# Two-layer graph network with Fourier-domain convolution, message passing and GRU update

A Trainium2 kernel in Tile, and a series of changes to it. Each change is traced through the code, then its result is given.

The kernel processes 64 graphs of 256 nodes and 256 features in four groups of 16. For each graph `layer0` normalises the adjacency, applies a linear map and a layer norm, and `layer1` computes a pointwise convolution, messages, a distance-weighted aggregation and the forward transform into `V` or, for graphs run ahead, into `V2`, from where it is copied to `V`. After a group, TensorE multiplies the frequencies in `V` by weights streamed from `ud`, VectorE runs the inverse transform into `xc_d`, and `gru` forms the gates from seven block products and writes `out`. The stages are Python generators advanced in turn, so the code order interleaves graphs, group products and gates. Tracked reads and writes give the semaphores between engines, pool slots are reused once their last access is done, and `tc.issue_after` adds ordering edges on one engine.

## The inputs

The reference program's inputs, by name, type and shape:

~~~text
x: float32 [64, 256, 256]
adj: float32 [64, 256, 256]
L0_gnn_W: float32 [256, 256]
L0_gnn_b: float32 [256]
L0_gnn_alpha: float32 [1]
L1_gnn_w_se: float32 [3, 256]
L1_gnn_b_se: float32 [3]
L1_gnn_conv1_w: float32 [256, 256, 1]
L1_gnn_bn1_g: float32 [256]
L1_gnn_bn1_b: float32 [256]
L1_gnn_bn1_m: float32 [256]
L1_gnn_bn1_v: float32 [256]
L1_gnn_conv2_w: float32 [256, 256, 17]
L1_gnn_bn2_g: float32 [256]
L1_gnn_bn2_b: float32 [256]
L1_gnn_bn2_m: float32 [256]
L1_gnn_bn2_v: float32 [256]
L1_gnn_w_msg: float32 [256, 256]
L1_gnn_b_msg: float32 [256]
L1_gnn_w_ih: float32 [768, 512]
L1_gnn_b_ih: float32 [768]
L1_gnn_w_hh: float32 [768, 256]
L1_gnn_b_hh: float32 [768]
~~~

## The kernel

This version passes the check below.

~~~python
import math
from contextlib import ExitStack
import concourse.bass as bass
import concourse.tile as tile
from concourse import mybir
from concourse.masks import make_identity
from concourse._compat import with_exitstack
F32 = mybir.dt.float32
AF = mybir.ActivationFunctionType
ALU = mybir.AluOpType
AX = mybir.AxisListType
P = 128
LN_EPS = 1e-5
BN_EPS = 1e-5
MIN_ALPHA = 1e-10
def bcast_rows(v, n, rows=P):
    return bass.AP(tensor=v.tensor, offset=v.offset, ap=[[0, rows], [1, n]])
@with_exitstack
def kernel_body(
    ctx: ExitStack,
    tc: tile.TileContext,
    x: bass.AP,
    adj: bass.AP,
    w0T: bass.AP,
    b0: bass.AP,
    alpha: bass.AP,
    w_seT: bass.AP,
    b_se: bass.AP,
    conv1T: bass.AP,
    bn1_g: bass.AP,
    bn1_b: bass.AP,
    bn1_m: bass.AP,
    bn1_v: bass.AP,
    conv2T: bass.AP,
    bn2_g: bass.AP,
    bn2_b: bass.AP,
    bn2_m: bass.AP,
    bn2_v: bass.AP,
    w_msgT: bass.AP,
    b_msg: bass.AP,
    w_ihT: bass.AP,
    b_ih: bass.AP,
    w_hhT: bass.AP,
    b_hh: bass.AP,
    out: bass.AP,
):
    nc = tc.nc
    B, N, D = x.shape
    TAPS = conv2T.shape[1]
    PAD = TAPS // 2
    NSE = w_seT.shape[1]
    NCH = N // P
    DCH = D // P
    FL, NT = 48, 32
    GT = N // NT
    RB = 32
    NB = P // RB
    Q = P // GT
    NQ = B // Q
    assert N == 256 and D == 256 and B % Q == 0 and TAPS == FL - NT + 1 and FL == 3 * NT // 2
    const = ctx.enter_context(tc.tile_pool(name="const", bufs=1))
    dram = ctx.enter_context(tc.tile_pool(name="dram", bufs=1, space=bass.MemoryType.DRAM))
    ps = ctx.enter_context(tc.tile_pool(name="ps", bufs=4, space=bass.MemoryType.PSUM))
    psacc = ctx.enter_context(tc.tile_pool(name="psacc", bufs=4, space=bass.MemoryType.PSUM))
    loads = ctx.enter_context(tc.tile_pool(name="loads", bufs=2))
    work = ctx.enter_context(tc.tile_pool(name="work", bufs=2))
    freq = ctx.enter_context(tc.tile_pool(name="freq", bufs=1))
    small = ctx.enter_context(tc.tile_pool(name="small", bufs=4))
    def bank(name):
        return ps.tile([P, 512], F32, tag="bank", name=name)
    def accbank(name):
        return psacc.tile([P, 512], F32, tag="acc", name=name)
    marks = []
    def mark(op, gates=0):
        marks.append((op.ins, gates))
    xin, ain = {}, {}
    order = ExitStack()
    def behind(op):
        order.close()
        order.enter_context(tc.issue_after(op.ins))
    def load(g):
        if g >= B:
            return
        ain[g] = loads.tile([P, NCH, N], F32, name="adj_t")
        nc.sync.dma_start(ain[g], adj[g].rearrange("(c p) m -> p c m", p=P))
        xin[g] = loads.tile([P, NCH, D], F32, name="x_t")
        nc.sync.dma_start(xin[g], x[g].rearrange("(c p) f -> p c f", p=P))
    w0 = const.tile([P, DCH, D], F32)
    b0_t = const.tile([P, D], F32)
    wc1 = const.tile([P, DCH, D + NSE], F32)
    wmsg = const.tile([P, DCH, D], F32)
    alpha_t = const.tile([P, 1], F32)
    vectors = const.tile([16, P], F32, name="bn_in")
    neg_half = const.tile([P, 4], F32)
    nc.vector.memset(neg_half, -0.5)
    load(0)
    nc.scalar.dma_start(alpha_t, bcast_rows(alpha, 1))
    warm = const.tile([P, 4], F32)
    nc.scalar.copy(warm, neg_half)
    for i, a in enumerate((bn1_g, bn2_g, bn1_b, bn2_b, bn1_m, bn2_m, bn1_v, bn2_v)):
        (nc.sync if i % 2 else nc.scalar).dma_start(vectors[2 * i : 2 * i + 2], a.rearrange("(c p) -> c p", p=P))
    nc.scalar.dma_start(w0, w0T.rearrange("(k p) o -> p k o", p=P))
    load(1)
    nc.sync.dma_start(b0_t, bcast_rows(b0, D))
    nc.sync.dma_start(wc1[:, :, :D], conv1T.rearrange("(k p) o -> p k o", p=P))
    nc.sync.dma_start(wc1[:, :, D:], w_seT.rearrange("(k p) o -> p k o", p=P))
    ident = const.tile([P, P], F32)
    make_identity(nc, ident)
    unit, others_only = ident[:, 0:1], const.tile([P, 1], F32, name="others_only")
    nc.vector.tensor_scalar(others_only, unit, -1.0, 1.0, op0=ALU.mult, op1=ALU.add)
    def without_first(w, top, engine):
        engine.tensor_tensor(w, w, top.unsqueeze(1).to_broadcast([P, DCH, top.shape[-1]]), op=ALU.subtract)
    nc.vector.tensor_scalar(alpha_t, alpha_t, MIN_ALPHA, None, op0=ALU.max)
    scols = const.tile([P, NCH, P], F32, name="scols")
    nc.gpsimd.memset(scols, 0.0)
    for c in (NSE, 32 + NSE):
        nc.gpsimd.memset(scols[:, :, c : c + 1], 1.0)
    HALF = 3 * DCH // 2
    HD = D // 2
    GN, GR, GZ, GI = range(4)
    wall = const.tile([P, 7, HALF, 3, HD], F32)
    B11, B21, B22, T1, T2, T3, T4 = range(7)
    bn_t = const.tile([P, D], F32)
    bn2_bias = const.tile([P, DCH], F32)
    def batch_norms(pool):
        scale = pool.tile([P, D], F32, name="scale")
        p = bank("p_bn")
        nc.tensor.transpose(p[:, :16], vectors, ident[:16, :16])
        cols = pool.tile([P, 4, 4], F32, name="bn")
        nc.vector.tensor_copy(cols.rearrange("p i n -> p (i n)"), p[:, :16])
        g, b, m, v = (cols[:, i, :] for i in range(4))
        nc.vector.tensor_scalar(v, v, BN_EPS, None, op0=ALU.add)
        nc.gpsimd.tensor_tensor(v, v, neg_half, op=ALU.pow)
        nc.vector.tensor_mul(g, g, v)
        nc.vector.tensor_mul(m, m, g)
        nc.vector.tensor_sub(b, b, m)
        nc.vector.tensor_copy(bn2_bias, b[:, 2:4])
        ones = pool.tile([P, P], F32, name="ones")
        nc.vector.memset(ones, 1.0)
        rows = [bank("p_norm") for _ in range(2)]
        for i, col in enumerate((g[:, 0:1], g[:, 1:2], b[:, 0:1], b[:, 1:2], g[:, 2:3], g[:, 3:4])):
            diagonal = pool.tile([P, P], F32, name="diagonal", bufs=2)
            nc.vector.tensor_scalar(diagonal, ident, col, None, op0=ALU.mult)
            nc.tensor.matmul(rows[i // 4][:, i % 4 * P : (i % 4 + 1) * P], ones, diagonal, start=True, stop=True)
        nc.scalar.activation(scale, rows[1][:, :D], AF.Copy, scale=2.0 / FL)
        nc.vector.tensor_mul(
            wc1[:, :, :D], wc1[:, :, :D], rows[0][:, :D].unsqueeze(1).to_broadcast([P, DCH, D])
        )
        nc.vector.tensor_copy(wc1[0:1, 0, :D], rows[0][0:1, D:])
        yield scale
    FREQ = tuple(3 * k for k in (-4, 2, -6, 1, 5, -7, -3)) + tuple(3 * k + 1 for k in (*range(8), *range(-8, 0)))
    NF = len(FREQ)
    RE = (1, 4, 6, 8, 9, 10, 11) + tuple(range(16, 32))
    IM = (3, 5, 7, 12, 13, 14, 15) + tuple(range(32, 48))
    NU = NF + 1
    GC = 5
    GW = 52
    NPARTS = 13
    KT = GC * TAPS
    TR = 16
    ud = [dram.tile([NU * GC, GW, D], F32, name=f"ud{i}") for i in range(3)]
    fwd = const.tile([P, GT // 2 + 2, FL], F32)
    DFT_W = {}
    def tables(pool):
        period = pool.tile([1, 25 * FL], F32, name="period")
        for k in range(FL):
            nc.vector.memset(period[:, k::FL], math.cos(2 * math.pi * k / FL))
        def wave(f, sine, n):
            first = 0 if not sine else (3 * FL // 4 if f > 0 else FL // 4)
            return period[:, first : first + abs(f) * (n - 1) + 1 : abs(f)]
        fwd_row = pool.tile([1, FL, FL], F32, name="fwd_row")
        w_row = pool.tile([1, TAPS, 2, NU], F32, name="w_row")
        nc.gpsimd.memset(fwd, 0.0)
        for r in range(2):
            nc.vector.memset(fwd_row[:, :, 2 * r], 1.0)
        nc.vector.memset(fwd_row[:, 1::2, 2], -1.0)
        for n, f in enumerate(FREQ):
            if f < 0 or f % 3 == 0:
                nc.vector.tensor_copy(fwd_row[:, :, RE[n]], wave(f, False, FL))
                nc.vector.tensor_copy(fwd_row[:, :, IM[n]], wave(-f, True, FL))
        parts = fwd_row[:, :, 16:].rearrange("p t (h n) -> p t h n", h=2)
        nc.vector.tensor_copy(parts[:, 0::2, :, :8], parts[:, 0::2, :, 8:])
        nc.vector.tensor_scalar(parts[:, 1::2, :, :8], parts[:, 1::2, :, 8:], -1.0, None, op0=ALU.mult)
        with tc.issue_after(DIAGONAL[0]):
            for r in range(2):
                nc.vector.memset(w_row[:, :, r, NF], (0.5, 1.0)[r])
            nc.vector.memset(w_row[:, 1::2, 1, NF], 0.0)
            for n0, n1 in ((0, 1), (1, 2), (2, 3), (3, 7), (7, NF)):
                nc.vector.tensor_copy(w_row[:, :, 0, n0:n1], fwd_row[:, :TAPS, RE[n0] : RE[n0] + n1 - n0])
            for n0, n1 in ((0, 1), (1, 2), (2, 3), (3, 7), (7, NF)):
                nc.vector.tensor_scalar(
                    w_row[:, :, 1, n0:n1], fwd_row[:, :TAPS, IM[n0] : IM[n0] + n1 - n0], -1.0, None, op0=ALU.mult
                )
        for j in range(GT // 2 + 2):
            first = NT * (j - 1) - PAD
            lo, hi = max(first, 0), min(first + FL, P)
            nc.sync.dma_start(fwd[lo:hi, j, :], fwd_row[:, lo - first : hi - first])
        wt = pool.tile([KT, 2 * NU], F32, name="wt")
        row = w_row.rearrange("p t h n -> p t (h n)")
        for c in range(GC):
            nc.sync.dma_start(wt[c * TR : (c + 1) * TR], row[:, :TR])
        nc.sync.dma_start(wt[GC * TR :], row[:, TR : TR + 1].to_broadcast([1, GC, 2 * NU]))
        mask = pool.tile([KT, GC], F32, name="mask")
        dft_w = DFT_W[0] = pool.tile([KT, 2, NU, GC], F32, name="dft_w")
        nc.vector.tensor_reduce(
            mask, ident[:KT, : GC * TR].rearrange("p (c t) -> p c t", c=GC), AX.X, ALU.add
        )
        nc.vector.tensor_add(mask, mask, ident[:KT, GC * TR : KT])
        nc.vector.tensor_mul(
            dft_w.rearrange("p h n c -> p (h n) c"), wt.unsqueeze(2).to_broadcast([KT, 2 * NU, GC]),
            mask.unsqueeze(1).to_broadcast([KT, 2 * NU, GC]),
        )
    TAPS_OF = {}
    def load_taps(pool, n):
        if n == NPARTS:
            return
        ng = GW // NPARTS
        tp = TAPS_OF[n] = pool.tile([KT, ng, D], F32, name="taps", bufs=2)
        def taps(c, t, count, step):
            channel = min(c * GW + n * ng, D - ng)
            return bass.AP(
                tensor=conv2T.tensor, offset=conv2T.offset + (channel * TAPS + t) * D,
                ap=[[step * D, count], [TAPS * D, ng], [1, D]],
            )
        for c in range(GC):
            nc.sync.dma_start(tp[c * TR : (c + 1) * TR], taps(c, 0, TR, 1))
        nc.sync.dma_start(tp[GC * TR : KT - 1], taps(0, TR, GC - 1, GW * TAPS))
        nc.sync.dma_start(tp[KT - 1 :], taps(GC - 1, TR, 1, 1))
    def weights(pool, n, scale):
        ng = GW // NPARTS
        load_taps(pool, n + 1)
        tp = TAPS_OF.pop(n)
        nc.vector.tensor_mul(tp, tp, scale[:KT].unsqueeze(1).to_broadcast([KT, ng, D]))
        m = NU * GC
        us = [pool.tile([m, ng, D], F32, name=f"u_set{i}", bufs=2) for i in range(4)]
        for i in range(2):
            for j in range(0, ng, 2):
                p = accbank("p_u").rearrange("p (g o) -> p g o", g=2)
                for h in range(2):
                    nc.tensor.matmul(
                        p[:m, h], DFT_W[0][:, i].rearrange("p n c -> p (n c)"), tp[:, j + h], start=True, stop=True
                    )
                nc.scalar.copy(us[i][:, j : j + 2], p[:m])
            if i == 1:
                nc.vector.tensor_sub(us[3], us[1], us[0])
                nc.gpsimd.tensor_tensor(us[2], us[0], us[1], op=ALU.add)
                for d, u in zip(ud, (us[0], us[3], us[2])):
                    nc.gpsimd.dma_start(d[:, n * ng : (n + 1) * ng], u)
            yield
    def layernorm(y, eps=LN_EPS):
        chunks = range(y.shape[1])
        st = small.tile([P, NCH, nc.vector.BN_STATS_DIM], F32, name="ln_st")
        mv = small.tile([P, NCH, nc.vector.BN_AGGR_DIM], F32, name="ln_mv")
        rs = small.tile([P, NCH], F32, name="ln_rs")
        for c in chunks:
            nc.vector.bn_stats(st[:, c, :], y[:, c, :])
            nc.vector.bn_aggr(mv[:, c, :], st[:, c, :])
        nc.vector.tensor_scalar(rs[:, : len(chunks)], mv[:, : len(chunks), 1], eps, None, op0=ALU.add)
        nc.gpsimd.tensor_tensor(rs[:, : len(chunks)], rs[:, : len(chunks)], neg_half[:, : len(chunks)], op=ALU.pow)
        yield
        mr = small.tile([P, NCH], F32, name="ln_mr")
        nc.vector.scalar_tensor_tensor(mr[:, : len(chunks)], mv[:, : len(chunks), 0], -1.0, rs[:, : len(chunks)], op0=ALU.mult, op1=ALU.mult)
        for c in chunks:
            nc.scalar.activation(
                y[:, c, :], y[:, c, :], AF.Identity, bias=mr[:, c : c + 1], scale=rs[:, c : c + 1]
            )
    xc_d = [dram.tile([Q, N, D], F32, name=f"xc_d{q}") for q in range(NQ)]
    x1_d = [dram.tile([Q, N, D], F32, name=f"x1_d{q}") for q in range(NQ)]
    xn_d = [dram.tile([P, 2 * DCH, N], F32, name=f"xn_d{g}") for g in range(B)]
    XN = {}
    ALONE = set()
    ADJT, X1, X_SCALED, DIAGONAL = {}, {}, {}, {}
    def layer0(g):
        a_t, x_t = ain.pop(g), xin.pop(g)
        adjT = work.tile([P, NCH, 3, P], F32, name="adjT", bufs=3)
        ADJT[g] = adjT
        deg = small.tile([P, NCH], F32, name="deg")
        def degrees():
            for c in range(NCH):
                nc.scalar.activation(
                    adjT[:, c, 0:2, :].rearrange("p n q -> p (n q)"), a_t[:, c, :], AF.Copy,
                    accum_out=deg[:, c : c + 1],
                )
        if g == 1:
            with tc.issue_after(X_SCALED[0]):
                degrees()
        else:
            degrees()
        nc.vector.scalar_tensor_tensor(deg, deg, 0.0, deg, op0=ALU.is_equal, op1=ALU.add)
        dis = small.tile([P, NCH], F32, name="dis")
        nc.gpsimd.tensor_tensor(dis, deg, neg_half[:, :NCH], op=ALU.pow)
        adeg = small.tile([P, NCH], F32, name="adeg")
        nc.vector.tensor_scalar(adeg, deg, alpha_t, None, op0=ALU.mult)
        p = bank("p_adjT").rearrange("p (c n) -> p c n", c=NCH)
        for mc in range(NCH):
            for c in range(NCH):
                nc.tensor.transpose(p[:, mc, c * P : (c + 1) * P], a_t[:, c, mc * P : (mc + 1) * P], ident)
        copied = nc.scalar.copy(adjT[:, :, 0:3:2, :], p.rearrange("p c (n q) -> p c n q", q=P))
        for mc in range(NCH):
            DIAGONAL[g] = nc.vector.scalar_tensor_tensor(
                adjT[:, mc, 1, :], ident, adeg[:, mc : mc + 1], adjT[:, mc, 2 * mc, :],
                op0=ALU.mult, op1=ALU.add,
            ).ins
        x1 = work.tile([P, NCH, D], F32, name="x1")
        X1[g] = x1
        with tc.issue_after(copied.ins) if g < 2 else ExitStack():
            for c in range(NCH):
                X_SCALED[g] = nc.scalar.activation(x1[:, c, :], x_t[:, c, :], AF.Copy, scale=dis[:, c : c + 1]).ins
        nc.gpsimd.tensor_tensor(x_t, x_t, b0_t.unsqueeze(1).to_broadcast([P, NCH, D]), op=ALU.add)
        yield
        hT = work.tile([P, DCH, N], F32, name="hT", bufs=1)
        p = bank("p_hT").rearrange("p (k n) -> p k n", k=DCH)
        for k in range(DCH):
            for mc in range(NCH):
                nc.tensor.matmul(
                    p[:, k, :], x1[:, mc, k * P : (k + 1) * P],
                    adjT[:, mc, 1 - mc : 3 - mc, :].rearrange("p n q -> p (n q)"),
                    start=mc == 0, stop=mc == NCH - 1,
                )
        nc.scalar.copy(hT, p)
        yield
        p = bank("p_out0").rearrange("p (c o) -> p c o", c=NCH)
        for c in range(NCH):
            for k in range(DCH):
                nc.tensor.matmul(
                    p[:, c, :], hT[:, k, c * P : (c + 1) * P], w0[:, k, :], start=k == 0, stop=k == DCH - 1
                )
        for c in range(NCH):
            mark(
                nc.vector.scalar_tensor_tensor(
                    x1[:, c, :], p[:, c, :], dis[:, c : c + 1], x_t[:, c, :], op0=ALU.mult, op1=ALU.add
                )
            )
        yield
        yield from layernorm(x1)
        nc.scalar.dma_start(x1_d[g // Q][g % Q].rearrange("(c p) d -> p c d", p=P), x1)
        yield
    def x1_transposed(g):
        x1 = X1.pop(g)
        xn = XN[g] = work.tile([P, 2 * DCH, N], F32, name="xn")
        p = bank("p_x1T").rearrange("p (k n) -> p k n", k=DCH)
        for k in range(DCH):
            for c in range(NCH):
                nc.tensor.transpose(p[:, k, c * P : (c + 1) * P], x1[:, c, k * P : (k + 1) * P], ident)
        nc.vector.tensor_scalar(xn[:, 0], p[:, 0], others_only, unit, op0=ALU.mult, op1=ALU.add)
        nc.scalar.copy(xn[:, 2 * DCH - 1], p[:, 1])
    def layer1(g, place):
        if g not in XN:
            x1_transposed(g)
        xn, adjT = XN.pop(g), ADJT.pop(g)
        x1T = xn[:, 0 : 2 * DCH : 2 * DCH - 1]
        yield
        h = work.tile([P, NCH, D], F32, name="h", bufs=1)
        cols = scols.rearrange("p c (q r) -> p c q r", r=32)
        for c in range(NCH):
            p = bank("p_conv1")[:, : D + NSE]
            for k in range(DCH):
                nc.tensor.matmul(
                    p, x1T[:, k, c * P : (c + 1) * P], wc1[:, k, :], start=k == 0, stop=k == DCH - 1
                )
            nc.scalar.activation(h[:, c, :], p[:, :D], AF.Relu)
            nc.scalar.copy(cols[:, c, :, :NSE], p[:, D:].unsqueeze(1).to_broadcast([P, 4, NSE]))
        s3 = cols[:, :, 0, :NSE]
        sq3 = small.tile([P, NCH, NSE], F32, name="sq3")
        nc.vector.scalar_tensor_tensor(sq3, s3, -1.0, s3, op0=ALU.mult, op1=ALU.mult)
        nsq = small.tile([P, NCH], F32, name="nsq")
        nc.vector.tensor_reduce(nsq, sq3, AX.X, ALU.add)
        last = nc.vector.tensor_scalar(
            cols[:, :, 2:4, NSE], nsq.unsqueeze(2).to_broadcast([P, NCH, 2]), 0.5, None, op0=ALU.mult
        )
        mark(last)
        mark(last)
        yield
        msg = work.tile([P, NCH, D], F32, name="msg", bufs=1)
        p = bank("p_msg").rearrange("p (c d) -> p c d", c=NCH)
        for c in range(NCH):
            for k in range(DCH):
                nc.tensor.matmul(
                    p[:, c, :], x1T[:, k, c * P : (c + 1) * P], wmsg[:, k, :], start=k == 0, stop=k == DCH - 1
                )
        mark(nc.scalar.activation(msg, p, AF.Relu))
        yield
        mid = GT // 2
        if TILES[0] is not V:
            AWAY.append(place)
        for k in range(DCH):
            p = bank("p_dft")
            for c, t0, t1 in ((0, 0, mid + 1), (1, mid - 1, GT)):
                first = t0 + 1 - c * mid
                nc.tensor.matmul(
                    p[:, t0 * FL : t1 * FL], h[:, c, k * P : (k + 1) * P],
                    fwd[:, first : first + t1 - t0, :].rearrange("p t f -> p (t f)"),
                    start=c == 0, stop=True, skip_group_check=c == 1,
                )
            nc.scalar.copy(
                TILES[0][:, :, k, place * GT : (place + 1) * GT],
                p[:, : GT * FL].rearrange("p (t f) -> p f t", f=FL),
            )
        yield
        p = bank("p_rows")
        for c in range(NCH):
            nc.tensor.transpose(p[:, c * P : (c + 1) * P], scols[:, c, :], ident)
        dl = work.tile([64, N], F32, name="dist_l", bufs=1)
        nc.scalar.copy(dl, p[0:64, :N])
        dr = work.tile([64, N], F32, name="dist_r", bufs=1)
        nc.vector.tensor_copy(dr, p[64:P, :N])
        yield
        aT = work.tile([P, NCH, 2, P], F32, name="aT", bufs=1)
        for c in range(NCH):
            rows = slice(32 * c, 32 * c + 32)
            p = bank("p_dist")[:, :N]
            nc.tensor.matmul(p, dl[rows, c * P : (c + 1) * P], dr[rows, :], start=True, stop=True)
            nc.scalar.activation(aT[:, c].rearrange("p n q -> p (n q)"), p, AF.Exp, bias=nsq[:, c : c + 1], scale=2.0)
        mark(nc.vector.tensor_mul(aT, aT, adjT[:, :, 0:3:2, :]))
        yield
        if g in ALONE:
            x1_transposed(g + 1)
        p = bank("p_nmp").rearrange("p (k n) -> p k n", k=DCH)
        for k in range(DCH):
            for mc in range(NCH):
                nc.tensor.matmul(
                    p[:, k, :], msg[:, mc, k * P : (k + 1) * P], aT[:, mc].rearrange("p n q -> p (n q)"),
                    start=mc == 0, stop=mc == NCH - 1,
                )
        nc.scalar.copy(xn[:, 1 : 1 + DCH], p)
        nc.scalar.dma_start(xn_d[g], xn)
        yield
    VM = freq.tile([P, FL, D], F32, name="VM")
    V, M = VM.rearrange("p f (k q) -> p f k q", k=DCH), VM
    TILES, AWAY = [V], []
    def load_u(n, i):
        u = ustream.tile([P, DCH, D], F32, name="u")
        nc.sync.dma_start(
            u, ud[i][n * GC : (n + 1) * GC].rearrange("c g o -> (c g) o")[:D].rearrange("(k p) o -> p k o", p=P)
        )
        return u
    def product(p, j, v, u):
        for k in range(DCH):
            nc.tensor.matmul(p[:, j * D : (j + 1) * D], v[:, k, :], u[:, k, :], start=k == 0, stop=k == DCH - 1)
    def half(p):
        return p.rearrange("p (j o) -> p j o", j=2)
    PAIRS = [(0,), (1, 2), (3, 4), (5, 6)] + [(7 + i, 15 + i) for i in (0, 4, 1, 5, 2, 6, 3, 7)]
    STEPS = len(PAIRS)
    KBANK = [accbank]
    AB = {}
    def of_pair(T, at, step):
        first, last = at[PAIRS[step][0]], at[PAIRS[step][-1]]
        return T[:, first : last + 1 : max(last - first, 1)]
    def sums(step):
        AB[step] = freq.tile([P, 2, DCH, P], F32, name="ab", bufs=2)
        nc.vector.tensor_add(AB[step][:, : len(PAIRS[step])], of_pair(V, RE, step), of_pair(V, IM, step))
    def products(step):
        ab = AB.pop(step)
        if step + 1 < STEPS:
            sums(step + 1)
        if step == 0:
            p = KBANK[0]("p_real")
            for r in range(2):
                product(p, r, V[:, 2 * r], load_u(NF, r))
            nc.scalar.copy(M[:, 0:3:2, :], half(p))
            sub2(M[:, 0, :], M[:, 2, :])
            yield
        count = len(PAIRS[step])
        re, im = of_pair(M, RE, step), of_pair(M, IM, step)
        p = {}
        for t, v in ((1, of_pair(V, RE, step)), (0, ab), (2, of_pair(V, IM, step))):
            q = KBANK[0](f"p_k{t}")
            for j, n in enumerate(PAIRS[step]):
                product(q, j, v[:, j], load_u(n, t))
            p[t] = half(q)[:, :count]
            if t == 0:
                nc.scalar.copy(re, p[0])
            elif t == 2:
                nc.vector.tensor_add(im, re, p[1])
                nc.vector.tensor_sub(re, re, p[2])
            yield
    def sub2(lo, hi):
        nc.vector.tensor_sub(hi, lo, hi)
        nc.vector.scalar_tensor_tensor(lo, lo, 2.0, hi, op0=ALU.mult, op1=ALU.subtract)
    def add2(lo, hi):
        nc.vector.tensor_add(hi, lo, hi)
        nc.vector.scalar_tensor_tensor(lo, lo, 2.0, hi, op0=ALU.mult, op1=ALU.subtract)
    def blocks(first, by, count=1):
        return bass.AP(
            tensor=M.tensor, offset=M.offset + first * D, ap=[list(M.ap[0]), [by * D, 2], [1, count * D]]
        )
    def four(re, im):
        by = im - re
        sub2(blocks(re, by, 2), blocks(re + 2, by, 2))
        yield
        sub2(blocks(re, by), blocks(re + 1, by))
        yield
        add2(M[:, re + 2, :], M[:, im + 3, :])
        yield
        sub2(M[:, im + 2, :], M[:, re + 3, :])
    stt = nc.vector.scalar_tensor_tensor
    def real_part(t, x, y, angle):
        c, s = math.cos(angle), math.sin(angle)
        if abs(c) >= abs(s):
            stt(t, y, -s / c, x, op0=ALU.mult, op1=ALU.add)
            return c
        stt(t, x, c / s, y, op0=ALU.mult, op1=ALU.subtract)
        return s
    def imaginary_part(t, x, y, angle):
        c, s = math.cos(angle), math.sin(angle)
        if abs(c) >= abs(s):
            stt(t, x, s / c, y, op0=ALU.mult, op1=ALU.add)
            return c
        stt(t, y, c / s, x, op0=ALU.mult, op1=ALU.add)
        return s
    def turned(re, im, angle):
        t = freq.tile([P, 2, D], F32, name="turn", bufs=2)
        x, y = M[:, re, :], M[:, im, :]
        real_part(t[:, int(re > im), :], x, y, angle)
        return imaginary_part(t[:, int(re < im), :], x, y, angle), t
    ORDER = (0, 2, 1, 3, 4, 6, 5, 7)
    def real_transform():
        sub2(M[:, 0:3:2, :], M[:, 1:4:2, :])
        yield
        sub2(M[:, 4:6, :].rearrange("p a o -> p (a o)"), M[:, 6:8, :].rearrange("p a o -> p (a o)"))
        add2(M[:, 6, :], M[:, 7, :])
        r = math.sqrt(0.5)
        for i, by in enumerate((-1.0, 1.0, -r, r)):
            stt(M[:, 4 + i, :], M[:, 4 + i, :], by, M[:, i, :], op0=ALU.mult, op1=ALU.add)
        stt(M[:, 0:4, :], M[:, 0:4, :], 2.0, M[:, 4:8, :], op0=ALU.mult, op1=ALU.subtract)
        yield
        run(four(8, 12))
        yield
        nc.vector.tensor_sub(M[:, 8, :], M[:, 0, :], M[:, 8, :])
        nc.vector.tensor_add(M[:, 12, :], M[:, 4, :], M[:, 12, :])
        for i, x, y in ((1, 9, 13), (2, 10, 14), (3, 15, 11)):
            angle = math.pi * ORDER[i] / 8
            t = freq.tile([P, 2, D], F32, name="turn", bufs=2)
            by = real_part(t[:, 0, :], M[:, x, :], M[:, y, :], angle)
            imaginary_part(t[:, 1, :], M[:, x, :], M[:, y, :], angle)
            stt(M[:, 8 + i, :], t[:, 0, :], -by, M[:, i, :], op0=ALU.mult, op1=ALU.add)
            stt(M[:, 12 + i, :], t[:, 1, :], by, M[:, 4 + i, :], op0=ALU.mult, op1=ALU.add)
            yield
        stt(M[:, 0:8, :], M[:, 0:8, :], 2.0, M[:, 8:16, :], op0=ALU.mult, op1=ALU.subtract)
        yield
    CR, CI = 16, 32
    def complex_begin(step):
        i = PAIRS[step][0] - 7
        sub2(blocks(CR + i, 16), blocks(CR + i + 8, 16))
        yield
        if i >= 4:
            i -= 4
            sub2(blocks(CR + i, 16), blocks(CR + i + 4, 16))
            yield
            add2(M[:, CR + 8 + i, :], M[:, CI + 12 + i, :])
            sub2(M[:, CI + 8 + i, :], M[:, CR + 12 + i, :])
            yield
    def four_turned(re, im, angle):
        by, low = abs(re - im), min(re, im)
        z = [blocks(low + i, by) for i in range(4)]
        c2, t2 = turned(re + 2, im + 2, 2 * angle)
        yield
        stt(z[2], t2, -c2, z[0], op0=ALU.mult, op1=ALU.add)
        stt(z[0], t2, c2, z[0], op0=ALU.mult, op1=ALU.add)
        yield
        c1, t1 = turned(re + 1, im + 1, angle)
        yield
        c3, t3 = turned(re + 3, im + 3, 3 * angle)
        yield
        stt(z[3], t3, -c3 / c1, t1, op0=ALU.mult, op1=ALU.add)
        stt(t1, t3, c3 / c1, t1, op0=ALU.mult, op1=ALU.add)
        yield
        stt(z[1], t1, -c1, z[0], op0=ALU.mult, op1=ALU.add)
        stt(z[0], t1, c1, z[0], op0=ALU.mult, op1=ALU.add)
        yield
        for lo, hi, by in ((re + 2, im + 3, c1), (im + 2, re + 3, -c1)):
            stt(M[:, hi, :], M[:, hi, :], by, M[:, lo, :], op0=ALU.mult, op1=ALU.add)
            stt(M[:, lo, :], M[:, lo, :], 2.0, M[:, hi, :], op0=ALU.mult, op1=ALU.subtract)
            yield
    def output(q, n, re, im):
        plain = M[:, n // 8 * 8 + ORDER.index(n % 8), :]
        x, y = M[:, re, :], M[:, im, :]
        t = freq.tile([P, 2, D], F32, name="turn", bufs=2)
        by = [real_part(t[:, j, :], x, y, 2 * math.pi * (n + 16 * j) / FL) for j in range(2)]
        yield
        low = min(re, im)
        for j in range(2):
            stt(M[:, low + 16 * j, :], t[:, j, :], by[j], plain, op0=ALU.mult, op1=ALU.add)
        nc.sync.dma_start(
            xc_d[q].rearrange("g (t a b) d -> (g t) a b d", a=2, b=16)[:, :, n, :], M[:, low : low + 17 : 16, :]
        )
        yield
    def complex_end(q):
        yield from four(CR, CI)
        yield
        for n, i, exchanged in ((0, 0, 0), (8, 1, 0), (4, 2, 0), (12, 3, 1)):
            yield from output(q, n, (CR, CI)[exchanged] + i, (CI, CR)[exchanged] + i)
        add2(M[:, CR + 4 : CR + 6, :], M[:, CI + 6 : CI + 8, :])
        yield
        sub2(M[:, CI + 4 : CI + 6, :], M[:, CR + 6 : CR + 8, :])
        yield
        for n, re, im, angle in ((2, CR + 4, CI + 4, math.pi / 4), (6, CI + 6, CR + 6, 3 * math.pi / 4)):
            low = min(re, im)
            c, t = turned(re + 1, im + 1, angle)
            yield
            stt(blocks(low + 1, 16), t, -c, blocks(low, 16), op0=ALU.mult, op1=ALU.add)
            stt(blocks(low, 16), t, c, blocks(low, 16), op0=ALU.mult, op1=ALU.add)
            yield
            yield from output(q, n, re, im)
            yield from output(q, n + 8, re + 1, im + 1)
        for n, re, im, angle in ((1, CR + 8, CI + 8, math.pi / 8), (3, CI + 12, CR + 12, 3 * math.pi / 8)):
            yield from four_turned(re, im, angle)
            yield from output(q, n, re, im)
            yield from output(q, n + 8, re + 1, im + 1)
            yield from output(q, n + 4, re + 2, im + 2)
            yield from output(q, n + 12, im + 3, re + 3)
    GATE, CONV, SUMS, OWN = {}, {}, {}, {}
    EARLY = 4
    def in_blocks(g):
        return g % Q < EARLY or g >= B - Q
    def load_conv(g):
        y = xc_d[g // Q][g % Q]
        if in_blocks(g):
            CONV[g] = gate.tile([P, DCH, N // RB, RB], F32, name="xc_blocks", tag="xc_g")
            for b in range(NB):
                nc.sync.dma_start(
                    CONV[g][b * RB : (b + 1) * RB],
                    y.rearrange("(s r) (k b j) -> b r k s j", r=RB, k=DCH, j=RB)[b],
                )
            return
        CONV[g] = gate.tile([P, NCH, D], F32, name="xc_g")
        nc.sync.dma_start(CONV[g], y.rearrange("(c p) d -> p c d", p=P))
    def load_gate(g):
        inputs = GATE[g] = gate.tile([P, 3 * DCH, N], F32, name="inputs")
        nc.sync.dma_start(inputs[:, : 2 * DCH], xn_d[g])
        if in_blocks(g):
            with nc.allow_non_contiguous_dma("one channel"):
                nc.sync.dma_start(inputs[0:1, 0], x1_d[g // Q][g % Q][:, 0:1].rearrange("n d -> d n"))
    def load_x1(g):
        OWN[g] = gate.tile([P, NCH, D], F32, name="x1_g")
        nc.sync.dma_start(OWN[g], x1_d[g // Q][g % Q].rearrange("(c p) d -> p c d", p=P))
    def sent(g):
        if not in_blocks(g):
            residual(g)
    def residual(g):
        nc.gpsimd.dma_start(
            CONV[g], x1_d[g // Q][g % Q].rearrange("(c p) d -> p c d", p=P), accum_op=ALU.add
        )
    def transposed(g):
        inputs = GATE[g]
        xcT = inputs[:, 2 * DCH :]
        if in_blocks(g):
            behind(nc.vector.transpose(xcT.rearrange("p k (s r) -> p k s r", r=RB), CONV.pop(g)))
            nc.gpsimd.tensor_tensor(xcT, xcT, inputs[:, 0 : 2 * DCH : 2 * DCH - 1], op=ALU.add)
            nc.gpsimd.memset(inputs[0:1, 0], 1.0)
            for k in range(DCH):
                nc.scalar.activation(xcT[:, k], xcT[:, k], AF.Relu, bias=bn2_bias[:, k : k + 1])
            return
        xc = CONV.pop(g)
        p = bank("p_xcT").rearrange("p (k n) -> p k n", k=DCH)
        for k in range(DCH):
            for c in range(NCH):
                nc.tensor.transpose(p[:, k, c * P : (c + 1) * P], xc[:, c, k * P : (k + 1) * P], ident)
        for k in range(DCH):
            nc.scalar.activation(xcT[:, k], p[:, k], AF.Relu, bias=bn2_bias[:, k : k + 1])
    def halves(inputs):
        return [inputs[:, i * HALF : (i + 1) * HALF, c * P : (c + 1) * P] for c in range(2) for i in range(2)]
    def input_sums(g, *which):
        A11, A12, A21, A22 = halves(GATE[g])
        S = SUMS.setdefault(g, {})
        for i in which:
            S[i] = gate.tile([P, HALF, P], F32, name=f"sums{i}", bufs=1)
            x, y, op = {
                1: (A21, A22, ALU.add), 2: (S.get(1), A11, ALU.subtract), 3: (A11, A21, ALU.subtract), 4: (A12, S.get(2), ALU.subtract),
            }[i]
            nc.gpsimd.tensor_tensor(S[i], x, y, op=op)
    NORMS = []
    def normed(g, part, y):
        yield from layernorm(y, 4 * LN_EPS)
        nc.scalar.dma_start(out[g].rearrange("(c p) d -> p c d", p=P)[:, part], y)
    def ended():
        while NORMS:
            run(NORMS.pop(0))
    def gru(g):
        following = g % Q + 1 < Q
        inputs, S = GATE.pop(g), SUMS.pop(g)
        G = gate.tile([P, NCH, 2, 4, HD], F32, name="G", bufs=1)
        if following:
            load_gate(g + 1)
        A11, A12, A21, A22 = halves(inputs)
        def product(a, b, p=None):
            first = p is None
            if first:
                p = accbank("p_g")
            for k in range(HALF):
                nc.tensor.matmul(
                    p[:, : 3 * HD] if k == 0 else p[:, HD:], a[:, k], wall[:, b, k].rearrange("p t d -> p (t d)"),
                    start=first and k == 0, stop=True, skip_group_check=not first or k > 0,
                )
            return p
        def quarter(c, h):
            return G[:, c, h].rearrange("p t d -> p (t d)")
        p1 = product(A11, B11)
        first = gate.tile([P, 4 * HD], F32, name="first", bufs=1)
        nc.scalar.copy(first, p1)
        p7 = product(S[3], T3)
        yield
        if following:
            sent(g + 1)
        p6 = product(S[2], T2)
        mark(nc.vector.tensor_add(quarter(0, 1), first, p6), 1)
        nc.vector.tensor_add(quarter(1, 1), quarter(0, 1), p7)
        product(A12, B21, p1)
        nc.scalar.copy(quarter(0, 0), p1)
        yield
        if following:
            transposed(g + 1)
        ended()
        load_x1(g)
        p5 = product(S[1], T1)
        mark(nc.vector.tensor_add(quarter(1, 1), quarter(1, 1), p5), 1)
        product(A22, T4, p7)
        mark(nc.vector.tensor_add(quarter(1, 0), quarter(0, 1), p7), 1)
        if following:
            input_sums(g + 1, 3, 1, 2)
        yield
        product(S[4], B22, p5)
        if following:
            input_sums(g + 1, 4)
        if g % Q + 2 < Q:
            load_conv(g + 2)
        x1 = OWN.pop(g)
        def squashed(c):
            rz = G[:, c, :, GR : GZ + 1, :].rearrange("p h t d -> p h (t d)")
            nc.scalar.activation(rz, rz, AF.Tanh, scale=0.5)
        squashed(1)
        def finished(part):
            both = G[:, part].rearrange("p c h t d -> p (c h) t d")
            chunks = both.shape[1] // 2
            r, z, n, i = (both[:, :, j, :] for j in (GR, GZ, GN, GI))
            nc.vector.scalar_tensor_tensor(n, r, 1.0, n, op0=ALU.add, op1=ALU.mult)
            i4 = i.rearrange("p (c h) d -> p c h d", h=2)
            bias = bn_t.rearrange("p (h d) -> p h d", h=2).unsqueeze(1).to_broadcast([P, chunks, 2, HD])
            nc.vector.tensor_tensor(i4, i4, bias, op=ALU.add)
            nc.vector.scalar_tensor_tensor(i, n, 0.5, i, op0=ALU.mult, op1=ALU.add)
            y = x1[:, part]
            yq = y.rearrange("p c (h d) -> p (c h) d", h=2)
            mark(nc.vector.scalar_tensor_tensor(yq, z, 3.0, yq, op0=ALU.add, op1=ALU.mult), 1)
            nc.scalar.activation(i, i, AF.Tanh)
            nc.vector.scalar_tensor_tensor(i, z, 1.0, i, op0=ALU.subtract, op1=ALU.mult)
            nc.vector.tensor_sub(yq, yq, i)
            NORMS.append(normed(g, part, y))
            next(NORMS[-1])
        if g == B - 1:
            finished(slice(1, 2))
            ended()
        mark(nc.vector.tensor_add(quarter(0, 1), quarter(0, 1), p5), 1)
        squashed(0)
        finished(slice(0, 1 if g == B - 1 else NCH))
        yield
    def merge(main, other, every=1):
        for i, _ in enumerate(main):
            yield
            if i % every == every - 1 and next(other, "end") != "end":
                yield
        yield from other
    def chain(*stages):
        for stage in stages:
            yield from stage
    def take(stage, n):
        for _ in range(n):
            if next(stage, "end") == "end":
                return
            yield
    def both(a, b):
        while [s for s in (a, b) if next(s, "end") != "end"]:
            yield
    def run(stage):
        for _ in stage:
            pass
    def paced(main, other, rate):
        marks.clear()
        due = 0
        for _ in main:
            for i, gates in marks:
                due += rate[gates]
                while due >= 1:
                    due -= 1
                    with tc.issue_after(i):
                        next(other, "end")
            marks.clear()
            yield
    PLACES = (("other",), ("layer0",), (), (), ("layer0",), ("other", "layer0"), ())
    STATS, APPLIED = len(PLACES) - 1, 2
    ENDS = [iter(())]
    def graphs(first, part, others):
        for i in part:
            load(first + i + 3)
            given = {"layer0": layer0(first + i + 2) if first + i + 2 < B else iter(()), "other": others[i]}
            for piece, _ in enumerate(layer1(first + i, i)):
                if piece == APPLIED:
                    run(ENDS.pop())
                    ENDS.append(given["layer0"])
                elif piece == STATS:
                    next(given["layer0"], "end")
                yield
                for name in PLACES[piece]:
                    if next(given[name], "end") != "end":
                        yield
            yield from given["other"]
    with tc.tile_pool(name="setup", bufs=1) as setup:
        load_taps(setup, 0)
        nc.sync.dma_start(wmsg, w_msgT.rearrange("(k p) o -> p k o", p=P))
        top = setup.tile([P, 2 * D + NSE], F32, name="top")
        nc.sync.dma_start(top[:, :D], bcast_rows(conv1T, D))
        nc.sync.dma_start(top[:, D : D + NSE], bcast_rows(w_seT, NSE))
        nc.sync.dma_start(top[:, D + NSE :], bcast_rows(w_msgT, D))
        without_first(wc1, top[:, : D + NSE], nc.gpsimd)
        without_first(wmsg, top[:, D + NSE :], nc.gpsimd)
        nc.gpsimd.dma_start(wc1[0:1, 0, D:], b_se.rearrange("(a d) -> a d", a=1))
        nc.gpsimd.dma_start(wmsg[0:1, 0], b_msg.rearrange("(a d) -> a d", a=1))
        firsts = merge(layer0(0), layer0(1))
        run(take(firsts, 2))
        load(2)
        tables(setup)
        run(firsts)
        scale2 = next(batch_norms(setup))
        def gate_weights():
            for b, i, h in ((B11, 0, 0), (T1, 0, 1), (B21, 1, 0), (B22, 1, 1)):
                at = slice(h * HD, (h + 1) * HD)
                own = w_hhT[i * P : (i + 1) * P].rearrange("p (t d) -> p t d", t=3)
                nc.sync.dma_start(wall[:, b, 0, 0:1], own[:, 2:3, at])
                nc.sync.dma_start(wall[:, b, 0, 1:3], own[:, 0:2, at])
                for k in range(DCH):
                    row = (D if i == 0 else 0) + k * P
                    nc.sync.dma_start(
                        wall[:, b, 1 + k], w_ihT[row : row + P].rearrange("p (t d) -> p t d", t=3)[:, :, at]
                    )
            top = setup.tile([P, 3, 2, HD], F32, name="hh_top", tag="taps", bufs=2)
            nc.sync.dma_start(top.rearrange("p t h d -> p (t h d)"), bcast_rows(w_hhT, 3 * D))
            rows = setup.tile([1, 2, 3, 2, HD], F32, name="gate_bias", tag="taps", bufs=2)
            for i, v in enumerate((b_hh, b_ih)):
                nc.sync.dma_start(rows[:, i].rearrange("p t h d -> p (t h d)"), v.rearrange("(a d) -> a d", a=1))
            nc.sync.dma_start(bn_t, bcast_rows(b_ih[2 * D :], D))
            yield
            for b, i, h in ((B11, 0, 0), (T1, 0, 1), (B21, 1, 0), (B22, 1, 1)):
                with tc.issue_after(marks[-1][0]):
                    w = wall[:, b, 0]
                    nc.vector.tensor_sub(w[:, GR : GZ + 1], w[:, GR : GZ + 1], top[:, 0:2, h])
                    nc.vector.tensor_sub(w[:, GN], w[:, GN], top[:, 2, h])
                    if i == 0:
                        nc.vector.tensor_add(w[0:1, GR : GZ + 1], rows[:, 0, 0:2, h], rows[:, 1, 0:2, h])
                        nc.vector.tensor_copy(w[0:1, GN], rows[:, 0, 2, h])
            yield
            for to, a, b in ((T3, B22, T1), (T1, T1, B11), (T2, B22, T1), (T4, B21, T2)):
                with tc.issue_after(marks[-1][0]):
                    nc.vector.tensor_sub(wall[:, to], wall[:, a], wall[:, b])
                yield
        more_weights = gate_weights()
        others = [weights(setup, i, scale2) for i in range(NPARTS)]
        others += [take(more_weights, i) for i in (1, 3, 2)]
        run(graphs(0, range(Q), others))
    ustream = ctx.enter_context(tc.tile_pool(name="ustream", bufs=6))
    def open_ahead(graphs):
        scope = ExitStack()
        pool = scope.enter_context(tc.tile_pool(name="ahead", bufs=1))
        return scope, graphs, pool.tile([P, FL, DCH, graphs * GT], F32, name="V2")
    def gates(q, part):
        for i in part:
            if i == 0:
                load_conv(q * Q)
                load_gate(q * Q)
                yield
                load_conv(q * Q + 1)
                sent(q * Q)
                yield
                transposed(q * Q)
                yield
                input_sums(q * Q, 3, 1, 2, 4)
                yield
            yield from gru(q * Q + i)
    def nothing():
        return iter(())
    RATES = ((1.2, 0), (1.0, 0.65), (1.0, 0.65), (0, 1.35))
    scope, AHEAD, V2 = open_ahead(12)
    def copies(V2):
        waiting = list(AWAY)
        AWAY.clear()
        TILES[0] = V
        for i in waiting:
            nc.scalar.copy(V[:, :, :, i * GT : (i + 1) * GT], V2[:, :, :, i * GT : (i + 1) * GT])
            yield
    late = nothing()
    for q in range(NQ):
        first = (q + 1) * Q
        more = q + 1 < NQ
        end = chain(complex_end(q), copies(V2) if more else iter(()))
        if more:
            if q:
                others = [take(late, 3 if i % 3 == 0 else 2) for i in range(AHEAD)]
            else:
                others = [nothing() for _ in range(AHEAD)]
                ALONE.update(range(first, first + AHEAD))
            TILES[0] = V2
            begin = graphs(first, range(AHEAD), others)
        KBANK[0] = bank if q else accbank
        sums(0)
        real = real_transform()
        for step in range(STEPS):
            if step < 4:
                run(products(step))
            else:
                run(merge(products(step), take(real, 1)))
                run(complex_begin(step))
            if q:
                run(take(late, (0, 1, 1, 1, 1, 1, 2, 1, 2, 1, 2, 1)[step] if more else step % 2))
            else:
                run(take(begin, 3))
        run(real)
        if not q:
            run(paced(begin, end, RATES[q]))
        elif more:
            run(paced(chain(merge(take(late, 20), take(begin, 6), 3), begin), end, RATES[q]))
        else:
            run(paced(late, end, RATES[q]))
            run(end)
        if more:
            run(late)
            run(end)
            if q == 0:
                scope.close()
                gate = ctx.enter_context(tc.tile_pool(name="gate", bufs=2))
            early = gates(q, range(EARLY))
            others = [take(early, 5 if q == 0 else 2) for _ in range(Q)]
            run(graphs(first, range(AHEAD, Q), others))
            run(early)
            if q == 0:
                scope, AHEAD, V2 = open_ahead(6)
                ctx.enter_context(scope)
            late = gates(q, range(EARLY, Q))
        else:
            run(gates(q, range(Q)))
    ended()
    order.close()
_OUT = ((64, 256, 256), "float32")
def kernel(**inputs):
    import numpy as _np
    import concourse.bacc as _bacc
    import concourse.tile as _tile
    from concourse import mybir as _mybir
    from concourse.bass_utils import run_bass_kernel_spmd as _run
    i = {k: _np.asarray(v) for k, v in inputs.items()}
    given = {
        "x": i["x"],
        "adj": i["adj"],
        "w0T": i["L0_gnn_W"].T,
        "b0": i["L0_gnn_b"],
        "alpha": i["L0_gnn_alpha"],
        "w_seT": i["L1_gnn_w_se"].T,
        "b_se": i["L1_gnn_b_se"],
        "conv1T": i["L1_gnn_conv1_w"][:, :, 0].T,
        "bn1_g": i["L1_gnn_bn1_g"],
        "bn1_b": i["L1_gnn_bn1_b"],
        "bn1_m": i["L1_gnn_bn1_m"],
        "bn1_v": i["L1_gnn_bn1_v"],
        "conv2T": i["L1_gnn_conv2_w"].transpose(1, 2, 0),
        "bn2_g": i["L1_gnn_bn2_g"],
        "bn2_b": i["L1_gnn_bn2_b"],
        "bn2_m": i["L1_gnn_bn2_m"],
        "bn2_v": i["L1_gnn_bn2_v"],
        "w_msgT": i["L1_gnn_w_msg"].T,
        "b_msg": i["L1_gnn_b_msg"],
        "w_ihT": i["L1_gnn_w_ih"].T,
        "b_ih": i["L1_gnn_b_ih"],
        "w_hhT": i["L1_gnn_w_hh"].T,
        "b_hh": i["L1_gnn_b_hh"],
    }
    nc = _bacc.Bacc("TRN2", target_bir_lowering=False, num_devices=1)
    arrays, args = {}, []
    for name, a in given.items():
        a = _np.ascontiguousarray(a)
        arrays[f"in_{name}_dram"] = a
        args.append(nc.dram_tensor(f"in_{name}_dram", a.shape, _mybir.dt.from_np(a.dtype), kind="ExternalInput").ap())
    shape, dtype = _OUT
    args.append(nc.dram_tensor("out_dram", shape, _mybir.dt.from_np(_np.dtype(dtype)), kind="ExternalOutput").ap())
    with _tile.TileContext(nc) as tc:
        kernel_body(tc, *args)
    r = _run(nc, [arrays], core_ids=[0])
    return r.results[0]["out_dram"]
~~~

## The check

Each version is built for the chip and then run in the instruction-level simulator with its race detector on. The run must end, and the outputs must be finite and agree with the reference within bounds. A version can fail by a data race (a PSUM bank conflict among them), a semaphore race, a deadlock, NaN or inf, wrong values, a read of memory that it has not written, or a refusal by the build. The simulator fills memory that was never written with NaN and refuses most reads of bytes that still belong to an earlier tile. Tile gives a tile its slot at its first write; tiles of one tag take their slots in the order in which the code first writes them, while other ready work may be reordered; a deadlock over slots is found when the kernel is built.

## Change 1, to the kernel above

~~~diff
--- before.py
+++ after.py
@@ -91,6 +91,7 @@
     wmsg = const.tile([P, DCH, D], F32)
     alpha_t = const.tile([P, 1], F32)
     vectors = const.tile([16, P], F32, name="bn_in")
+    unused = const.tile([P, N], F32, name="unused")
     neg_half = const.tile([P, 4], F32)
     nc.vector.memset(neg_half, -0.5)
     load(0)
@@ -278,7 +279,7 @@
         def degrees():
             for c in range(NCH):
                 nc.scalar.activation(
-                    adjT[:, c, 0:2, :].rearrange("p n q -> p (n q)"), a_t[:, c, :], AF.Copy,
+                    unused, a_t[:, c, :], AF.Copy,
                     accum_out=deg[:, c : c + 1],
                 )
         if g == 1:
@@ -335,7 +336,7 @@
         yield from layernorm(x1)
         nc.scalar.dma_start(x1_d[g // Q][g % Q].rearrange("(c p) d -> p c d", p=P), x1)
         yield
-    def x1_transposed(g):
+    def x1_transposed(g, alone=False):
         x1 = X1.pop(g)
         xn = XN[g] = work.tile([P, 2 * DCH, N], F32, name="xn")
         p = bank("p_x1T").rearrange("p (k n) -> p k n", k=DCH)
@@ -883,7 +884,8 @@
         AWAY.clear()
         TILES[0] = V
         for i in waiting:
-            nc.scalar.copy(V[:, :, :, i * GT : (i + 1) * GT], V2[:, :, :, i * GT : (i + 1) * GT])
+            copy = nc.vector.tensor_copy if i % 2 else nc.scalar.copy
+            copy(V[:, :, :, i * GT : (i + 1) * GT], V2[:, :, :, i * GT : (i + 1) * GT])
             yield
     late = nothing()
     for q in range(NQ):
~~~

The change sends the discarded output of `degrees` to one shared tile `unused`, adds an unread `alone` parameter to `x1_transposed`, and gives the copies for odd places in `copies` to VectorE. Two things are to be checked: whether all pools still fit in SBUF beside `unused`, and whether `adjT`, now first written by the copy from `p_adjT`, gets its slots without a circular wait.

`unused` is `[P, N]` F32 with N = 256, hence 1024 bytes a partition in `const`. The other lasting tiles take 139 KiB. `setup` brings 66.6 KiB; after it closes, `ustream`, `gate` and the six-graph `V2` bring 12, 36 and 18. With `unused` the peaks are 206.7 and 206.1 KiB, below the 208 KiB usable. Only ScalarE activations write the tile.

`adjT` has `bufs=3`. `graphs` starts `layer0(first + i + 2)` at piece 1 of `layer1(first + i)`, so while graph g runs, g and g+1 hold slots and g+2 asks for the third. That slot belonged to g−1, whose last reader, `nc.vector.tensor_mul(aT, aT, adjT[:, :, 0:3:2, :])`, lies in the completed `layer1` of g−1. The copy from `p_adjT` therefore waits on earlier code alone, and the `issue_after` edges also point backwards, so no circle forms. This copy writes planes 0 and 2 and the `DIAGONAL` instruction writes plane 1; all planes that the matmuls and `tensor_mul` read are written. The odd copies move the same elements from `V2` to the disjoint tile `V`, and their tracked accesses give the waits on VectorE as they did on ScalarE.

Verdict: it passes the check.

Result: the version passed the check.

## Change 2, on top of change 1

~~~diff
--- before.py
+++ after.py
@@ -343,7 +343,10 @@
         for k in range(DCH):
             for c in range(NCH):
                 nc.tensor.transpose(p[:, k, c * P : (c + 1) * P], x1[:, c, k * P : (k + 1) * P], ident)
-        nc.vector.tensor_scalar(xn[:, 0], p[:, 0], others_only, unit, op0=ALU.mult, op1=ALU.add)
+        if alone:
+            nc.scalar.activation(xn[:, 0], p[:, 0], AF.Identity, bias=unit, scale=others_only)
+        else:
+            nc.vector.tensor_scalar(xn[:, 0], p[:, 0], others_only, unit, op0=ALU.mult, op1=ALU.add)
         nc.scalar.copy(xn[:, 2 * DCH - 1], p[:, 1])
     def layer1(g, place):
         if g not in XN:
@@ -404,7 +407,10 @@
         dl = work.tile([64, N], F32, name="dist_l", bufs=1)
         nc.scalar.copy(dl, p[0:64, :N])
         dr = work.tile([64, N], F32, name="dist_r", bufs=1)
-        nc.vector.tensor_copy(dr, p[64:P, :N])
+        if g in ALONE:
+            nc.scalar.copy(dr, p[64:P, :N])
+        else:
+            nc.vector.tensor_copy(dr, p[64:P, :N])
         yield
         aT = work.tile([P, NCH, 2, P], F32, name="aT", bufs=1)
         for c in range(NCH):
@@ -415,7 +421,7 @@
         mark(nc.vector.tensor_mul(aT, aT, adjT[:, :, 0:3:2, :]))
         yield
         if g in ALONE:
-            x1_transposed(g + 1)
+            x1_transposed(g + 1, True)
         p = bank("p_nmp").rearrange("p (k n) -> p k n", k=DCH)
         for k in range(DCH):
             for mc in range(NCH):
~~~

The change moves the copy into `dr` for graphs in `ALONE`, and the write of `xn[:, 0]` when `x1_transposed` is called with `alone` true, from VectorE to ScalarE. Two things are to be checked: whether the activation with `bias=unit` and `scale=others_only` yields the replaced instruction's values, and whether ScalarE may copy PSUM partitions 64 to 127 into `dr` at partitions 0 to 63.

`unit` is column 0 of `ident`: 1 in partition 0, 0 elsewhere. `others_only` is `unit` times −1 plus 1: 0 in partition 0, 1 elsewhere. An activation forms scale times input plus bias, so `AF.Identity` gives 0·p + 1 = 1 in partition 0 and 1·p + 0 = p in the rest, as the multiply and add did. No product or sum here needs rounding. `layernorm` already passes `[P, 1]` bias and scale to `AF.Identity`. The `xn` slot, one of two, comes from graph g−1, whose `nc.scalar.dma_start(xn_d[g], xn)` stands earlier in the code.

`p[64:P, :N]` covers 64 partitions from 64, and `dr` is `[64, N]` from 0. On the Trainium skill's page "SBUF — State Buffer", each operand of ScalarE has its own start address and the instruction one count of active channels, here 64 for both. Row 64+r thus lands in row r, beside `dl`, and `dl[rows, ...]` and `dr[rows, :]` meet on equal partitions. For graphs in `ALONE`, ScalarE alone now reads this bank.

Verdict: it passes the check.

Result: the version passed the check.

## Change 3, on top of change 2

~~~diff
--- before.py
+++ after.py
@@ -91,7 +91,6 @@
     wmsg = const.tile([P, DCH, D], F32)
     alpha_t = const.tile([P, 1], F32)
     vectors = const.tile([16, P], F32, name="bn_in")
-    unused = const.tile([P, N], F32, name="unused")
     neg_half = const.tile([P, 4], F32)
     nc.vector.memset(neg_half, -0.5)
     load(0)
@@ -279,7 +278,7 @@
         def degrees():
             for c in range(NCH):
                 nc.scalar.activation(
-                    unused, a_t[:, c, :], AF.Copy,
+                    adjT[:, c, 0:2, :].rearrange("p n q -> p (n q)"), a_t[:, c, :], AF.Copy,
                     accum_out=deg[:, c : c + 1],
                 )
         if g == 1:
@@ -287,7 +286,9 @@
                 degrees()
         else:
             degrees()
-        nc.vector.scalar_tensor_tensor(deg, deg, 0.0, deg, op0=ALU.is_equal, op1=ALU.add)
+        (nc.gpsimd if g in ALONE else nc.vector).scalar_tensor_tensor(
+            deg, deg, 0.0, deg, op0=ALU.is_equal, op1=ALU.add
+        )
         dis = small.tile([P, NCH], F32, name="dis")
         nc.gpsimd.tensor_tensor(dis, deg, neg_half[:, :NCH], op=ALU.pow)
         adeg = small.tile([P, NCH], F32, name="adeg")
~~~

The change removes `unused`, returns the discarded output of `degrees` to `adjT`, and issues the zero-degree correction of `deg` on GpSimd for graphs in `ALONE`. Two things are to be checked: whether GpSimd accepts `scalar_tensor_tensor` with `is_equal` and `add` on `deg`, and whether `adjT`, first written in `degrees`, gets its slot without a circular wait and holds only its final values when read.

`ALONE.update(range(first, first + AHEAD))` runs at `q` = 0 with `first` 16 and `AHEAD` 12, so `ALONE` holds 16 to 27. Graphs up to 17 passed this line inside the `setup` block, while `ALONE` was empty. At step 0, `run(take(begin, 3))` advances `graphs` three times: to piece 0 of `layer1(16)`, to piece 1, then through `PLACES[1]` into `layer0(18)`. As 18 is in `ALONE`, `(nc.gpsimd if g in ALONE else nc.vector).scalar_tensor_tensor(` picks GpSimd. The Trainium skill's page "VectorE: DVE Perf Modes" names `scalar_tensor_tensor` among the Vector instructions; it exists for that engine only, whatever its two operations. The build refuses this call.

`adjT` has three slots, and g+2 takes the one of g−1, whose last reader is in a completed `layer1`. `degrees` fills planes 0 and 1; the copy from `p_adjT` then overwrites planes 0 and 2 and the `DIAGONAL` instruction plane 1, before the matmuls. This place holds, so the engine of the `deg` correction decides.

Verdict: the build refuses it.

Result: the version was refused by the build.

~~~text
ValueError: I-2842: Engine Pool is invalid for TensorScalarPtr instruction. Must be DVE. A scalar_tensor_tensor runs only on the Vector engine (DVE), and the compiler refuses the program. Use nc.vector.scalar_tensor_tensor
  line 782, in run: for _ in stage:
  line 775, in take: if next(stage, "end") == "end":
  line 811, in graphs: if next(given[name], "end") != "end":
  line 289, in layer0: (nc.gpsimd if g in ALONE else nc.vector).scalar_tensor_tensor(
~~~

## Change 4, on top of change 2

~~~diff
--- before.py
+++ after.py
@@ -279,7 +279,7 @@
         def degrees():
             for c in range(NCH):
                 nc.scalar.activation(
-                    unused, a_t[:, c, :], AF.Copy,
+                    adjT[:, c, 0:2, :].rearrange("p n q -> p (n q)"), a_t[:, c, :], AF.Copy,
                     accum_out=deg[:, c : c + 1],
                 )
         if g == 1:
@@ -287,7 +287,9 @@
                 degrees()
         else:
             degrees()
-        nc.vector.scalar_tensor_tensor(deg, deg, 0.0, deg, op0=ALU.is_equal, op1=ALU.add)
+        (nc.gpsimd if g in ALONE else nc.vector).scalar_tensor_tensor(
+            deg, deg, 0.0, deg, op0=ALU.is_equal, op1=ALU.add
+        )
         dis = small.tile([P, NCH], F32, name="dis")
         nc.gpsimd.tensor_tensor(dis, deg, neg_half[:, :NCH], op=ALU.pow)
         adeg = small.tile([P, NCH], F32, name="adeg")
~~~

The change returns the discarded output of `degrees` to `adjT`, keeps the declaration of `unused`, and issues the zero-degree correction of `deg` on GpSimd for graphs in `ALONE`. Two things are to be checked: whether the build accepts the `const` tile `unused` with no instruction that writes or reads it, and whether GpSimd accepts `scalar_tensor_tensor` with `is_equal` and `add` on `deg`.

The diff keeps `unused = const.tile([P, N], F32, name="unused")` and takes away its only writer, the activation in `degrees`. A tile gets its slot at its first write, so `unused` takes none, and it is an operand of no instruction. Even 1024 reserved bytes a partition would bring the pools to 206.7 KiB of 208 usable. This place holds.

The correction of `deg` is now issued through `(nc.gpsimd if g in ALONE else nc.vector)`. During `setup`, `ALONE` is empty, and `run(graphs(0, range(Q), others))` starts `layer0` for graphs up to 17, whose correction stays on VectorE. At `q` = 0 the set receives 16 to 27, and `begin` becomes `graphs(first, range(AHEAD), others)` with `first` 16. The third advance in `run(take(begin, 3))` at step 0 enters `layer0(18)`; 18 is a member, so `nc.gpsimd` gets the call. `scalar_tensor_tensor` is an instruction of VectorE alone, however small its operand: `deg` is only `[P, 2]`. The build checks the engine as the call is traced and refuses the program there.

Verdict: the build refuses it.

Result: the version was refused by the build.

~~~text
ValueError: I-2843: Engine Pool is invalid for TensorScalarPtr instruction. Must be DVE. A scalar_tensor_tensor runs only on the Vector engine (DVE), and the compiler refuses the program. Use nc.vector.scalar_tensor_tensor
  line 783, in run: for _ in stage:
  line 776, in take: if next(stage, "end") == "end":
  line 812, in graphs: if next(given[name], "end") != "end":
  line 290, in layer0: (nc.gpsimd if g in ALONE else nc.vector).scalar_tensor_tensor(
~~~
